# Two-layer gated graph propagation with layer normalisation and a hyperbolic linear map

A Trainium2 kernel in raw Bass, and a series of changes to it. Each change is traced through the code, then its result is given.

SP streams 128-row tiles of `adjT` into a ring of five slots in `A`. For most tiles ACT copies each half into a high part and DVE subtracts to get the low part; PE then accumulates three products per block in PSUM, while the tiles in `WHOLE` are multiplied unsplit. The first 144 tiles serve the first layer and, for some pairs, also the second; the remaining tiles finish the second layer in the row order `ROWS`. Row epilogues (gating, norms, tanh and log steps, normalisation) are hung at fixed half-tile places by `first_places` and `second_places`; SP issues their reloads and stores at fixed tiles of its own loading loop, or after it. Hand-written semaphores such as `hi`, `lo`, `used`, `res` and `res_stored` carry all ordering between the engines.

## The inputs

The reference program's inputs, by name, type and shape:

~~~text
x: float32 [6144, 128]
adj: float32 [6144, 6144]
L0_gnn_u: float32 [6144, 2]
L0_gnn_W1: float32 [128, 128]
L0_gnn_b1: float32 [128]
L0_gnn_W2: float32 [128, 128]
L0_gnn_b2: float32 [128]
L0_gnn_Wg: float32 [256, 128]
L0_gnn_bg: float32 [128]
L0_gnn_Wn: float32 [128, 2]
L0_gnn_bn: float32 [2]
L0_gnn_g_in: float32 [128]
L0_gnn_b_in: float32 [128]
L0_gnn_g_out: float32 [128]
L0_gnn_b_out: float32 [128]
L1_gnn_weight: float32 [128, 128]
L1_gnn_bias: float32 [128]
~~~

## The kernel

This version passes the check below. Parts that the changes do not touch are left out, as marked.

~~~python
from contextlib import ExitStack
import concourse.bass as bass
from concourse import mybir
F32 = mybir.dt.float32
F32R = mybir.dt.float32r
BF16 = mybir.dt.bfloat16
ALU = mybir.AluOpType
ACT = mybir.ActivationFunctionType
P = 128
BLK = 4
CW = BLK * P
GW = BLK * CW
HW = GW // 2
RING = 5
SPLITS = 4
AREA = 2 * CW
WHOLE_FIRST = {0: range(12)}
WHOLE_SECOND = ()
ADD_ON_PE = 4
SUBTRACT_ON_DVE = 4
ON_DVE_FROM = 11
LN_EPS = 1e-5
U_EPS = 1e-10
MIN_NORM = 1e-15
MIN_NORM2 = 1e-30
MAX_NORM = 0.996
ATANH_CLIP = 0.9999998807907104
ATANH_MAX_NORM = 3.1063027
SERIES_BELOW2 = 0.0025
def known(c):
    return max(0, c - 1 if c >= CLOSE else c - 2)
def first_layer_row(c, nch):
    both, single = list(range(known(c))), list(range(known(c), nch))
    out = []
    for k in range(nch):
        if (2 * (k + 1) * known(c) + nch) // (2 * nch) > (2 * k * known(c) + nch) // (2 * nch):
            out.append((c, both.pop(0), True, True))
        else:
            out.append((c, single.pop(0), True, False))
    return out
def second_layer(nch):
    a, b = nch - 2, nch - 1
    opening = ([(0, q) for q in range(a)] + [(1, q) for q in range(a)] + [(0, a), (1, a)]
               + [(2, q) for q in range(4)] + [(0, b)] + [(2, q) for q in range(4, 8)] + [(1, b)]
               + [(2, q) for q in range(8, nch)])
    rows, left = [0, 1, 2], list(range(3, nch))
    while left:
        rows.append(left.pop(0))
        if left:
            rows.append(left.pop())
    tiles = opening + [(c, q) for c in rows[3:] for q in range(known(c), nch)]
    return [(c, q, False, True) for c, q in tiles], rows
LATE = 6
STORE_AFTER = 15
RELOAD_AFTER = 4
CLOSE = 12
DVE_FIRST = {"m2m": (5, 0), "part": (4, 2), "gate": (3, 0), "q": (7, 0), "fuse": (9, 5), "stats1": (9, 7),
             "nm1": (10, 9), "resid": (10, 9), "curv0": (14, 3), "affine": (11, 10), "stats2": (13, 10),
             "curv1": (18, 13), "nm2": (14, 12), "curv2": (18, 13), "tc": (20, 15), "k": (20, 19), "beta": (22, 21),
             "xtl": (24, 22)}
ACT_FIRST = {"mx": (2, 0), "tq": (9, 2), "tanh": (9, 5), "y1": (13, 10), "x1": (19, 14), "x1t": (19, 21),
             "ln": (20, 16), "scale": (21, 21), "xth": (24, 23)}
PE_FIRST = {"l0": (2, 0), "tr": (14, 12), "mx": (21, 19)}
DVE_SECOND = {"take": 3, "floor": 7, "norms": 11, "add": 15, "mean": 18}
ACT_SECOND = {"relu": 7, "tanh": 14, "norm": 21}
PE_SECOND = {"turn": 2}
def split_homes(halves, nch):
    n2 = 2 * nch * nch
    pairs = {("ring", i): (0, n2 * 9) for i in range(SPLITS)}
    pairs.update({("early", i): (0, 2 * nch * (6 if i < 2 else 10)) for i in range(4)})
    pairs.update({("late", i): (n2, n2 * 9) for i in range(6)})
    free = {k: a for k, (a, b) in pairs.items()}
    home, wait, last = {}, {}, {}
    for m in halves:
        k = min((k for k in pairs if m < pairs[k][1]), key=lambda k: (free[k], k))
        home[m], wait[m] = k, free[k]
        free[k], last[k] = m + 1, m
    return home, wait, last
def build(nc, x, adjT, u, w1, b1, w2, b2, wg, bg, wn, bn, g_in, b_in, g_out, b_out, w_hyp, b_hyp, out):
    N = x.shape[0] * x.shape[1] // P
    NCH = N // CW
    NB = N // P
    assert NCH == 12
    again, ROWS = second_layer(NCH)
    TILES = [t for c in range(NCH) for t in first_layer_row(c, NCH)] + again
    NT = len(TILES)
    N2 = NCH * NCH
    ORDER = {c: o for o, c in enumerate(ROWS)}
    ENDS = [2 * (1 + max(n for n in range(N2, NT) if TILES[n][0] == c)) for c in ROWS]
    FIRST = {(c, l2): min(n for n, t in enumerate(TILES) if t[0] == c and t[3 if l2 else 2] and (n < N2 or known(c) == 0 or not l2))
             for c in range(NCH) for l2 in (False, True) if not l2 or known(c)}
    PART_ROWS = [c for c in range(NCH) if known(c)]
    LASTBOTH = {c: max(n for n in range(N2) if TILES[n][0] == c and TILES[n][3]) for c in PART_ROWS}
    START2 = {c: min(n for n in range(N2, NT) if TILES[n][0] == c) for c in range(NCH)}
    STOP2 = {c: max(n for n in range(N2, NT) if TILES[n][0] == c) for c in range(NCH)}
    WHOLE = {n for n, (c, q, l1, l2) in enumerate(TILES) if n < N2 and q in WHOLE_FIRST.get(c, ())
             or n >= N2 and q in WHOLE_SECOND}
    HALVES = [m for m in range(2 * NT) if m // 2 not in WHOLE]
    SPLIT_COUNT = {m: i + 1 for i, m in enumerate(HALVES)}
    HOME, FREE, LAST_USE = split_homes(HALVES, NCH)
    with ExitStack() as ctx:
        def sb(name, shape, dt=F32):
            return ctx.enter_context(nc.sbuf_tensor(name, shape, dt))
        A = sb("A", [P, RING, GW])
        AH = sb("AH", [P, SPLITS, HW], F32R)
        AL = sb("AL", [P, SPLITS, HW], F32R)
        FULL = sb("FULL", [P, 3, CW])
        XGH = sb("XGH", [P, N], F32R)
        XGL = sb("XGL", [P, N], F32R)
        XTH = sb("XTH", [P, N], F32R)
        XTL = sb("XTL", [P, N], F32R)
        PART = sb("PART", [P, len(PART_ROWS), CW])
        XR = sb("XR", [P, CW])
        XNT = sb("XNT", [P, CW])
        GB = sb("GB", [P, CW])
        TH = sb("TH", [P, CW])
        FU = sb("FU", [P, CW])
        X1 = sb("X1", [P, CW])
        X1T = sb("X1T", [P, CW])
        HY = sb("HY", [P, CW])
        JUNK = sb("JUNK", [P, 2 * CW], BF16)
        IW = sb("IW", [P, P + 2])
        ident = IW[:, 0:P]
        RX = sb("RX", [P, 2 * P])
        RS = sb("RS", [P, 3 * P])
        RM = sb("RM", [P, P + 1])
        GINC = sb("GINC", [P, 1])
        BINC = sb("BINC", [P, 1])
        GOUT = sb("GOUT", [P, P])
        BOUT = sb("BOUT", [P, P])
        HB = sb("HB", [P, P])
        HBC = sb("HBC", [P, 1])
        BNB = sb("BNB", [P, 2])
        BP = sb("BP", [P, CW], BF16)
        BR = sb("BR", [P, CW], BF16)
        ones = sb("ones", [P, P], BF16)
        NHALF = sb("NHALF", [P, 2 * BLK])
        NEG = sb("NEG", [P, BLK])
        B4 = PART[:, 0, :]
        WH = PART[:, 1, 0:P]
        U = sb("U", [P, NB * 2])
        LG = sb("LG", [P, 2, BLK, 2])
        TOP = sb("TOP", [P, 2, BLK])
        SM = sb("SM", [P, 2, BLK])
        GATE = sb("GATE", [P, NB])
        GATET = sb("GATET", [NB, P])
        BS = sb("BS", [P, BLK, 6])
        MVP = sb("MVP", [P, 3, BLK, 2])
        VP = sb("VP", [P, 3, BLK])
        RSP = sb("RSP", [P, 3, BLK])
        NMP = sb("NMP", [P, 3, BLK])
# ... lines 152 to 159 left out
        SR = sb("SR", [P, 2, 2 * BLK])
        SINV = sb("SINV", [P, 2, 2 * BLK])
        third = {n: sb("e_" + n, [P, 2, BLK]) for n in ("w", "nr", "t", "th", "rc", "cf", "coef", "v", "rs", "nm")}
        y2 = sb("y2", [P, 1])
        hbs = sb("hbs", [P, 5])
        PS = ctx.enter_context(nc.psum_tensor("PS", [P, 8, CW], F32))
        E = PS[:, 4:8, :]
        xnt_dram = nc.dram_tensor("xnt_scratch", [NCH * P, CW], F32).ap()
        gate_dram = nc.dram_tensor("gate_scratch", [NCH, CW], F32).ap()
        x1_dram = nc.dram_tensor("x1_scratch", [NCH * P, CW], F32).ap()
        S = {}
        for name in (
                "ld0", "ld1", "ld2", "ld3", "ld4", "ld5", "hi", "lo", "used",
                "xin0", "xin1", "xin2", "urow", "norm_vecs", "weights", "vecs", "const", "ident_ready",
                "gum1", "gum2", "gumbel", "pre_v", "pre_rs", "pre_nm", "pre_y", "pre_tr", "pre_xt", "pre_x",
                "gate_arg", "gate_exp", "gates", "xgf", "xgh", "xgl", "gate_tr", "gate_rows", "gate_stored",
                "xnt_stored0", "xnt_stored1", "epi_in",
                "hb_sq", "hb_norm", "hb_tanh", "hb_ready", "y2_ready", "rm_psum", "rm_ready", "wt_scaled", "bias_ready",
                "s1_gated", "l0_mm", "tanh", "v1", "rs1", "nm1", "y1", "v2", "rs2", "nm2", "x1_ready", "x1_stored",
                "x1_tr", "x1t", "mx", "sq1", "m2m", "minv", "q", "tq", "n8", "inv8", "tc", "lns", "alphabeta", "scaled",
                "h", "xth", "xtl", "part_saved",
                "s2_taken", "s2_tr", "coef", "relu", "sq3", "s2max", "s2inv", "n3", "th3", "x1_back", "v3", "rs3", "nm3", "res",
                "res_stored", "dve_link", "pool_link"):
            S[name] = ctx.enter_context(nc.semaphore("s_" + name))
        block = ctx.enter_context(nc.Block())
        class Link:
            def __init__(self, eng, s, nop=False):
                self.eng, self.s, self.nop, self.n = eng, s, nop, 0
            def __call__(self, ins):
                self.n += 1
                ins.then_inc(self.s, 1)
                self.eng.wait_ge(self.s, self.n)
                if self.nop:
                    self.eng.nop(nofuse=True)
        def wait_n(eng, name, value):
            if value > 0:
                eng.wait_ge(S[name], value)
        def b4(ap):
            return ap.rearrange("p (o d) -> p o d", o=1).to_broadcast([P, BLK, P])
        def v4(ap):
            return ap.rearrange("p (b d) -> p b d", b=BLK)
        def blk(t):
            return slice(t * P, (t + 1) * P)
        def xcols(c):
            return slice(c * CW, (c + 1) * CW)
        XIN = (XR, FU, GB)
        YB = (TH, X1)
        XNTB = (XNT, X1T)
        TAKEN = (GB, XNT)
        RELU = (TH, HY)
        RESULT = (XR, X1T, FU, X1)
        def tbank(k):
            return PS[:, 4 + 3 * (k % 2), :]
        def xbanks(k):
            return PS[:, 5:7, :] if k % 2 == 0 else PS[:, 2:4, :]
        def xcell(k, t):
            return xbanks(k)[:, t // 2, (t % 2) * (P + 2):(t % 2) * (P + 2) + P + 2]
        def xlogits(k):
            return xbanks(k)[:, :, 0:2 * (P + 2)].rearrange("p b (i c) -> p b i c", c=P + 2)[:, :, :, P:P + 2]
        def gate_cols(k):
            return slice(k * BLK, (k + 1) * BLK)
        def area(m, ring, first_features, second_features):
            kind, i = HOME[m]
            if kind == "ring":
                return ring[:, i, :]
            at, features = (i + 2, second_features) if kind == "early" else (i, first_features)
            return features[:, at * AREA:(at + 1) * AREA]
        def high(m):
            return area(m, AH, XGH, XTH)
        def low(m):
            return area(m, AL, XGL, XTL)
        def whole(q):
            return FULL[:, q % 3, :]
        def rows_at(c):
            front = c - 1 if 1 <= c <= NCH else None
            back = c - 2 if 2 <= c <= NCH + 1 else None
            return front, back
        def first_places(table):
            out = {}
            for c in range(1, NCH + 2):
                for event, after in table.items():
                    out.setdefault(2 * NCH * c + after[c > LATE], []).append((event, c))
            return out
        def second_places(table):
            out = {}
            for o, end in enumerate(ENDS):
                for event, after in table.items():
                    out.setdefault(end + after, []).append((event, o))
            return out
        def last_place(*tables):
            return max(max(t) for t in tables) + 1
        @block.sync
        def _(sp):
            def load_x(k):
                if k >= 3:
                    sp.wait_ge(S["pre_y"], k - 2)
                sp.dma_start(XIN[k % 3][:, :], x[k * P:(k + 1) * P, :]).then_inc(S[f"xin{k % 3}"], 16)
            def store_xnt(k):
                sp.wait_ge(S["pre_xt"], k + 1)
                sp.dma_start(xnt_dram[k * P:(k + 1) * P, :], XNTB[k % 2][:, :]).then_inc(S[f"xnt_stored{k % 2}"], 16)
            def load_a(n):
                c, q = TILES[n][:2]
                if n >= RING:
                    if n - RING in WHOLE:
                        sp.wait_ge(S["used"], 2 * (n - RING + 1))
                    else:
                        sp.wait_ge(S["lo"], SPLIT_COUNT[2 * (n - RING) + 1])
                row = (c * NCH + q) * P
                sp.dma_start(A[:, n % RING, :], adjT[row:row + P, :]).then_inc(S[f"ld{n % RING}"], 16)
            def load_front(f):
                wait_n(sp, "l0_mm", f)
                wait_n(sp, "v2", f)
                sp.dma_start(GB[:, :], gate_dram[f:f + 1, :].partition_broadcast(P)).then_inc(S["epi_in"], 16)
                sp.dma_start(XNT[:, :], xnt_dram[f * P:(f + 1) * P, :]).then_inc(S["epi_in"], 16)
                sp.dma_start(XR[:, :], x[f * P:(f + 1) * P, :]).then_inc(S["epi_in"], 16)
            def store_x1(f):
                sp.wait_ge(S["x1_ready"], f + 1)
                sp.dma_start(x1_dram[f * P:(f + 1) * P, :], X1[:, :]).then_inc(S["x1_stored"], 16)
            def reload(o):
                c = ROWS[o]
                if o == 0:
                    sp.wait_ge(S["x1_stored"], 16 * NCH)
                    sp.wait_ge(S["v2"], NCH)
                if o == 1:
                    sp.wait_ge(S["mx"], NCH)
                if o == 2:
                    sp.wait_ge(S["x1_ready"], NCH)
                if o == 3:
                    sp.wait_ge(S["x1_tr"], NCH)
                if o >= 4:
                    sp.wait_ge(S["res_stored"], 16 * (o - 3))
                sp.dma_start(RESULT[o % 4][:, :], x1_dram[c * P:(c + 1) * P, :]).then_inc(S["x1_back"], 16)
            def store(o):
                c = ROWS[o]
                sp.wait_ge(S["res"], o + 1)
                sp.dma_start(out[c * P:(c + 1) * P, :], RESULT[o % 4][:, :]).then_inc(S["res_stored"], 16)
            load_x(0)
            for t, v in ((GINC, g_in), (BINC, b_in)):
                sp.dma_start(t[:, :], v.rearrange("(p o) -> p o", o=1)).then_inc(S["norm_vecs"], 16)
            sp.dma_start(U[:, :], u).then_inc(S["urow"], 16)
            sp.dma_start(BNB[:, :], bn.partition_broadcast(P)).then_inc(S["urow"], 16)
            sp.dma_start(IW[:, P:P + 2], wn).then_inc(S["norm_vecs"], 16)
            load_x(1)
            load_x(2)
            load_a(0)
# ... lines 305 to 327 left out
            for n in range(NCH + 3, NT):
# ... lines 329 to 333 left out
                    sp.wait_ge(S["gate_stored"], 16)
                    sp.wait_ge(S["xnt_stored0"], 16 * (NCH // 2))
                    sp.wait_ge(S["xnt_stored1"], 16 * (NCH // 2))
                    load_front(0)
                if c >= 2 and c <= NCH + 1 and k == 0:
                    store_x1(c - 2)
                if 1 <= c < NCH and k == 10:
                    load_front(c)
                for o, end in enumerate(ENDS):
                    if n == end // 2 + STORE_AFTER:
                        store(o)
                    if n == end // 2 + RELOAD_AFTER:
                        reload(o)
                load_a(n)
            for o, end in enumerate(ENDS):
                if end // 2 + RELOAD_AFTER >= NT:
                    reload(o)
            for o, end in enumerate(ENDS):
                if end // 2 + STORE_AFTER >= NT:
                    store(o)
            sp.wait_ge(S["res_stored"], 16 * NCH)
        @block.gpsimd
        def _(pool):
            g = nc.gpsimd
            r = {k: v[:, :] for k, v in small.items()}
            link = Link(pool, S["pool_link"], nop=True)
            g.memset(ident, 0.0).then_inc(S["ident_ready"], 1)
            g.memset(ones[:, :], 1.0)
            g.memset(NHALF[:, :], -0.5)
            g.memset(NEG[:, :], -1.0)
# ... lines 364 to 368 left out
            def rstd_pre(k):
                pool.wait_ge(S["pre_v"], k + 1)
                pool.nop(nofuse=True)
                g.tensor_tensor(RSP[:, k % 3, :], VP[:, k % 3, :], NHALF[:, 0:BLK], ALU.pow).then_inc(S["pre_rs"], 1)
# ... lines 373 to 389 left out
            def pow_half(after, count, dst, src, done):
                pool.wait_ge(S[after], count)
                pool.nop(nofuse=True)
                g.tensor_tensor(dst, src, NHALF[:, 0:src.shape[-1]], ALU.pow).then_inc(S[done], 1)
            def first(event, c):
                front, back = rows_at(c)
                if event == "m2m" and back is not None:
                    pow_half("m2m", back + 1, r["minv"], r["m2m"], "minv")
                if event == "stats1" and front is not None:
                    pow_half("v1", front + 1, r["rs1"], r["v1"], "rs1")
                if event == "stats2" and front is not None:
                    pow_half("v2", front + 1, r["rs2"], r["v2"], "rs2")
                if event == "curv2":
                    part = slice(0 if front is not None else BLK, 2 * BLK if back is not None else BLK)
                    pow_half("n8", c, pair["inv"][:, part], pair["n"][:, part], "inv8")
            def second(event, o):
# ... lines 406 to 409 left out
                if event == "floor" and o < ON_DVE_FROM:
                    pool.wait_ge(S["sq3"], o + 1)
                    pool.nop(nofuse=True)
                    link(g.tensor_scalar(sr, sr, MIN_NORM2, None, ALU.max))
# ... lines 414 to 435 left out
        def _(act):
# ... lines 437 to 442 left out
            def normalize(k):
                act.wait_ge(S["pre_nm"], k + 1)
                wait_n(act, "pre_tr", k - 1)
                for t in range(BLK):
                    last = a.activation(YB[k % 2][:, blk(t)], XIN[k % 3][:, blk(t)], ACT.Identity,
                                        bias=NMP[:, k % 3, t:t + 1], scale=RSP[:, k % 3, t:t + 1])
                last.then_inc(S["pre_y"], 1)
            def transposed(k):
                if k == 0:
                    act.wait_ge(S["norm_vecs"], 48)
                act.wait_ge(S["pre_tr"], k + 1)
                wait_n(act, "pre_x", k - 1)
                wait_n(act, f"xnt_stored{k % 2}", 16 * (k // 2))
                a.activation(XNTB[k % 2][:, :], tbank(k), ACT.Identity, bias=BINC[:, 0:1],
                             scale=GINC[:, 0:1]).then_inc(S["pre_xt"], 1)
            def gate_exp(k):
                act.wait_ge(S["gate_arg"], k + 1)
                a.activation(LG[:, k % 2, :, :], LG[:, k % 2, :, :], ACT.Exp).then_inc(S["gate_exp"], 1)
            def gated(k):
                act.wait_ge(S["gates"], k + 1)
                wait_n(act, "used", 2 * (k - 2))
                wait_n(act, "xgl", k - 2)
                for t in range(BLK):
                    last = a.activation(whole(k)[:, blk(t)], xcell(k, t)[:, 0:P], ACT.Copy,
                                        scale=GATE[:, k * BLK + t:k * BLK + t + 1])
                last.then_inc(S["xgf"], 1)
            def gated_high(k):
                act.wait_ge(S["xgf"], k + 1)
                a.activation(XGH[:, xcols(k)], whole(k), ACT.Copy).then_inc(S["xgh"], 1)
            def split_high(m):
                n, h = m // 2, m % 2
                if n in WHOLE:
                    return
                if h == 0:
                    act.wait_ge(S[f"ld{n % RING}"], 16 * (n // RING + 1))
                wait_n(act, "used", FREE[m])
                a.activation(high(m), A[:, n % RING, h * HW:(h + 1) * HW], ACT.Copy).then_inc(S["hi"], 1)
            def hyp_setup(k):
                if k == 1:
                    act.wait_ge(S["vecs"], 128)
                    a.activation(JUNK[:, 0:P], HB[:, :], ACT.Square, accum_out=hbs[:, 0:1]).then_inc(S["hb_sq"], 1)
                if k == 4:
                    act.wait_ge(S["hb_norm"], 1)
                    a.activation(hbs[:, 4:5], hbs[:, 3:4], ACT.Tanh).then_inc(S["hb_tanh"], 1)
                if k == 7:
                    act.wait_ge(S["hb_ready"], 1)
                    a.activation(JUNK[:, 0:P], HB[:, :], ACT.Square, accum_out=y2[:, 0:1]).then_inc(S["y2_ready"], 1)
# ... lines 490 to 510 left out
            def first(event, c):
# ... lines 512 to 519 left out
                if event == "tq" and back is not None:
                    act.wait_ge(S["q"], back + 1)
                    a.activation(r["th"], r["q"], ACT.Tanh).then_inc(S["tq"], 1)
                if event == "tanh" and front is not None:
                    act.wait_ge(S["l0_mm"], front + 1)
                    a.activation(v4(TH[:, :]), E[:, :, P:2 * P], ACT.Tanh, scale=0.5).then_inc(S["tanh"], 1)
                if event == "y1" and front is not None:
                    act.wait_ge(S["nm1"], front + 1)
# ... lines 528 to 541 left out
                if event == "ln":
                    part = slice(0 if front is not None else BLK, 2 * BLK if back is not None else BLK)
                    act.wait_ge(S["tc"], c)
                    a.activation(pair["la"][:, part], pair["tc"][:, part], ACT.Ln, bias=1.0, scale=1.0)
# ... lines 546 to 551 left out
                if event == "xth" and back is not None and back not in WHOLE_SECOND:
                    act.wait_ge(S["h"], back + 1)
                    act.wait_ge(S["used"], 2 * NCH * back)
                    a.activation(XTH[:, xcols(back)], HY[:, :], ACT.Copy).then_inc(S["xth"], 1)
            def result(event, o):
                i = o % 2
                if event == "relu":
                    act.wait_ge(S["s2_tr"], o + 1)
                    if o == 1:
                        act.wait_ge(S["h"], NCH)
                    wait_n(act, "v3", o - 1)
                    a.activation(RELU[i][:, :], E[:, i, :], ACT.Relu).then_inc(S["relu"], 1)
                    for t in range(BLK):
                        a.activation(JUNK[:, blk(t)], E[:, i, blk(t)], ACT.Square, accum_out=SR[:, i, t:t + 1])
                    act.wait_ge(S["relu"], o + 1)
                    for t in range(BLK):
                        last = a.activation(JUNK[:, blk(BLK + t)], RELU[i][:, blk(t)], ACT.Square, accum_out=SR[:, i, BLK + t:BLK + t + 1])
                    last.then_inc(S["sq3"], 1)
                if event == "tanh":
                    act.wait_ge(S["n3"], o + 1)
                    a.activation(third["th"][:, i, :], third["t"][:, i, :], ACT.Tanh).then_inc(S["th3"], 1)
                if event == "norm":
                    act.wait_ge(S["nm3"], o + 1)
                    for t in range(BLK):
                        last = a.activation(RESULT[o % 4][:, blk(t)], RESULT[o % 4][:, blk(t)], ACT.Identity,
                                            bias=third["nm"][:, i, t:t + 1], scale=third["rs"][:, i, t:t + 1])
                    last.then_inc(S["res"], 1)
            act.wait_ge(S["rm_psum"], 1)
            a.activation(RM[:, :], PS[:, 4, 0:P + 1], ACT.Copy).then_inc(S["rm_ready"], 1)
            events, results = first_places(ACT_FIRST), second_places(ACT_SECOND)
            for m in range(2 * NCH, max(2 * NT, last_place(events, results))):
                if m < 2 * NT:
                    split_high(m)
                for event, c in events.get(m, []):
                    first(event, c)
                for event, o in results.get(m, []):
                    result(event, o)
        @block.vector
        def _(dve):
            v = nc.vector
            r = {k: t[:, :] for k, t in small.items()}
            link = Link(dve, S["dve_link"])
            dve.wait_ge(S["urow"], 32)
            v.tensor_scalar(U[:, :], U[:, :], U_EPS, 1.0, ALU.max, ALU.min).then_inc(S["gum1"], 1)
            def stats(src, mv, var, done):
                for t in range(BLK):
                    last = v.bn_stats(BS[:, t, :], src[:, blk(t)])
                link(last)
                dve.nop(nofuse=True)
                for t in range(BLK):
                    last = v.bn_aggr(mv[:, t, :], BS[:, t, :])
                link(last)
                v.tensor_scalar(var, mv[:, :, 1], LN_EPS, None, ALU.add).then_inc(S[done], 1)
            def neg_mean(mv, rs, nm, done):
                v.scalar_tensor_tensor(out=nm, in0=mv[:, :, 0], scalar=-1.0, in1=rs, op0=ALU.mult,
                                       op1=ALU.mult).then_inc(S[done], 1)
            def stats_pre(k):
                dve.wait_ge(S[f"xin{k % 3}"], 16 * (k // 3 + 1))
                wait_n(dve, "pre_rs", k - 2)
                stats(XIN[k % 3], MVP[:, k % 3, :, :], VP[:, k % 3, :], "pre_v")
            def neg_mean_pre(k):
                dve.wait_ge(S["pre_rs"], k + 1)
                wait_n(dve, "pre_y", k - 2)
                neg_mean(MVP[:, k % 3, :, :], RSP[:, k % 3, :], NMP[:, k % 3, :], "pre_nm")
            def gate_begin(k):
                lg, top = LG[:, k % 2, :, :], TOP[:, k % 2, :]
                dve.wait_ge(S["pre_x"], k + 1)
                link(v.tensor_tensor(lg.rearrange("p (b i) c -> p b i c", b=2), xlogits(k),
                                     U[:, k * 2 * BLK:(k + 1) * 2 * BLK].rearrange("p (b i c) -> p b i c", b=2, c=2), ALU.add))
                link(v.tensor_tensor(top, lg[:, :, 0], lg[:, :, 1], ALU.max))
                v.tensor_tensor(lg, lg, top.rearrange("p (b o) -> p b o", o=1).to_broadcast([P, BLK, 2]),
                                ALU.subtract).then_inc(S["gate_arg"], 1)
            def gate_end(k):
                lg, top, sm, gate = LG[:, k % 2, :, :], TOP[:, k % 2, :], SM[:, k % 2, :], GATE[:, gate_cols(k)]
                dve.wait_ge(S["gate_exp"], k + 1)
                link(v.tensor_tensor(sm, lg[:, :, 0], lg[:, :, 1], ALU.add))
                link(v.reciprocal(sm, sm))
                link(v.tensor_tensor(lg, lg, sm.rearrange("p (b o) -> p b o", o=1).to_broadcast([P, BLK, 2]), ALU.mult))
                link(v.tensor_tensor(top, lg[:, :, 1], lg[:, :, 0], ALU.is_gt))
                link(v.tensor_tensor(top, top, lg[:, :, 1], ALU.add))
                v.tensor_tensor(gate, top, lg[:, :, 1], ALU.subtract).then_inc(S["gates"], 1)
            def gated_low(k):
                dve.wait_ge(S["xgh"], k + 1)
                v.tensor_tensor(XGL[:, xcols(k)], whole(k), XGH[:, xcols(k)].bitcast(F32),
                                ALU.subtract).then_inc(S["xgl"], 1)
            def split_low(m):
                n, h = m // 2, m % 2
                if n in WHOLE:
                    return
                dve.wait_ge(S["hi"], SPLIT_COUNT[m])
                v.tensor_tensor(low(m), A[:, n % RING, h * HW:(h + 1) * HW], high(m).bitcast(F32),
                                ALU.subtract).then_inc(S["lo"], 1)
            def prepare():
                dve.wait_ge(S["weights"], 16 * 6)
                v.tensor_scalar(RX[:, 0:P], RX[:, 0:P], 0.5, None, ALU.mult)
                v.tensor_scalar(RS[:, 0:P], RS[:, 0:P], -0.5, None, ALU.mult).then_inc(S["wt_scaled"], 1)
                dve.wait_ge(S["vecs"], 128)
                dve.wait_ge(S["const"], 1)
                link(v.tensor_tensor(B4[:, 0:P], B4[:, 0:P], B4[:, 2 * P:3 * P], ALU.subtract))
                v.tensor_scalar(B4[:, 0:P], B4[:, 0:P], 0.5, None, ALU.mult)
                link(v.tensor_scalar(B4[:, 3 * P:], B4[:, 3 * P:], 0.5, None, ALU.mult))
                for row in (0, 32):
                    v.tensor_copy(BP[row:row + 1, :], B4[row:row + 1, :])
                    link(v.tensor_copy(BR[:, :], B4[:, :]))
                    link(v.tensor_tensor(B4[:, :], B4[:, :], BR[:, :], ALU.subtract))
                v.tensor_copy(BP[64:65, :], B4[64:65, :]).then_inc(S["bias_ready"], 1)
# ... lines 658 to 673 left out
            stats_pre(3)
            gate_begin(1)
            for k in range(NCH):
                if k + 3 < NCH:
                    neg_mean_pre(k + 3)
                if k + 1 < NCH:
                    gate_end(k + 1)
                if k + 4 < NCH:
                    stats_pre(k + 4)
                gated_low(k)
                if k + 2 < NCH:
                    gate_begin(k + 2)
            prepare()
            def curvature(stage, back):
                if stage == 0:
                    dve.wait_ge(S["tq"], back + 1)
                    if back == 0:
                        dve.wait_ge(S["y2_ready"], 1)
                    v.scalar_tensor_tensor(out=r["rsc"], in0=r["th"], scalar=MAX_NORM, in1=r["minv"], op0=ALU.min, op1=ALU.mult)
                    link(v.tensor_scalar(r["tq"], r["th"], MAX_NORM, None, ALU.min))
                    v.tensor_tensor(r["x2"], r["tq"], r["tq"], ALU.mult)
                    link(v.scalar_tensor_tensor(out=r["w"], in0=r["rsc"], scalar=2.0, in1=r["pxy"], op0=ALU.mult, op1=ALU.mult))
                    v.tensor_scalar(r["uu"], r["w"], 1.0, None, ALU.add)
                    v.tensor_scalar(r["a"], r["w"], 1.0, y2[:, 0:1], ALU.add, ALU.add)
                    link(v.tensor_scalar(r["b"], r["x2"], -1.0, 1.0, ALU.mult, ALU.add))
                if stage == 1:
                    v.scalar_tensor_tensor(out=r["den"], in0=r["x2"], scalar=y2[:, 0:1], in1=r["uu"], op0=ALU.mult, op1=ALU.add)
                    v.tensor_tensor(r["ax"], r["a"], r["x2"], ALU.mult)
                    v.tensor_tensor(r["ra"], r["a"], r["rsc"], ALU.mult)
                    v.scalar_tensor_tensor(out=r["bb"], in0=r["b"], scalar=y2[:, 0:1], in1=r["b"], op0=ALU.mult, op1=ALU.mult)
                    link(v.tensor_tensor(r["bw"], r["b"], r["w"], ALU.mult))
                    v.tensor_scalar(r["den"], r["den"], MIN_NORM, None, ALU.max)
                    link(v.tensor_tensor(r["num"], r["ax"], r["bw"], ALU.add))
                    v.reciprocal(r["den"], r["den"])
                    link(v.tensor_tensor(r["num"], r["num"], r["a"], ALU.mult))
                if stage == 2:
                    link(v.tensor_tensor(r["num"], r["num"], r["bb"], ALU.add))
                    link(v.tensor_tensor(r["num"], r["num"], r["den"], ALU.mult))
                    link(v.tensor_tensor(r["num"], r["num"], r["den"], ALU.mult))
                    return v.tensor_scalar(pair["n"][:, BLK:], r["num"], MIN_NORM2, None, ALU.max)
            def first(event, c):
                front, back = rows_at(c)
                part = slice(0 if front is not None else BLK, 2 * BLK if back is not None else BLK)
                p8 = {k: t[:, part] for k, t in pair.items()}
                if event == "m2m" and back is not None:
                    dve.wait_ge(S["sq1"], back + 1)
                    v.tensor_scalar(r["m2m"], r["m2"], MIN_NORM2, None, ALU.max).then_inc(S["m2m"], 1)
                if event == "part" and c - 1 in PART_ROWS:
                    dve.wait_ge(S["used"], 2 * (LASTBOTH[c - 1] + 1))
                    v.tensor_copy(PART[:, PART_ROWS.index(c - 1), :],
                                  PS[:, 2 + (c - 1) % 2, :]).then_inc(S["part_saved"], 1)
                if event == "gate" and front is not None:
                    dve.wait_ge(S["used"], 2 * NCH * c)
                    dve.wait_ge(S["epi_in"], 48 * (front + 1))
                    v.tensor_tensor(GB[:, :], PS[:, front % 2, :], GB[:, :], ALU.mult).then_inc(S["s1_gated"], 1)
# ... lines 729 to 732 left out
                if event == "fuse" and front is not None:
                    dve.wait_ge(S["tanh"], front + 1)
                    link(v.scalar_tensor_tensor(out=v4(FU[:, :]), in0=v4(TH[:, :]), scalar=1.0, in1=E[:, :, 0:P],
                                                op0=ALU.add, op1=ALU.mult))
# ... lines 737 to 793 left out
                if event == "beta" and back is not None:
                    dst = whole(back) if back in WHOLE_SECOND else HY
                    if back in WHOLE_SECOND:
                        dve.wait_ge(S["used"], 2 * N2)
                    for t in range(BLK):
                        dve.wait_ge(S["scaled"], BLK * back + t + 1)
# ... lines 800 to 806 left out
            def result(event, o):
                i, c = o % 2, ROWS[o]
                e = {k: t[:, i, :] for k, t in third.items()}
                if event == "take":
                    dve.wait_ge(S["used"], ENDS[o])
                    wait_n(dve, "s2_tr", o - 1)
                    acc = PS[:, o % 4, :]
# ... lines 814 to 817 left out
                if event == "floor" and o >= ON_DVE_FROM:
                    dve.wait_ge(S["sq3"], o + 1)
                    v.tensor_scalar(SR[:, i, :], SR[:, i, :], MIN_NORM2, None, ALU.max).then_inc(S["s2max"], 1)
                if event == "norms" and o >= ON_DVE_FROM:
# ... lines 822 to 842 left out
                if event == "mean":
                    dve.wait_ge(S["rs3"], o + 1)
                    wait_n(dve, "res", o - 1)
                    neg_mean(MV3[:, i, :, :], e["rs"], e["nm"], "nm3")
            events, results = first_places(DVE_FIRST), second_places(DVE_SECOND)
# ... lines 848 to 855 left out
        def _(pe):
# ... lines 857 to 859 left out
            def transposes(k):
                pe.wait_ge(S["pre_y"], k + 1)
                wait_n(pe, "pre_xt", k - 1)
                for t in range(BLK):
                    last = p.transpose(tbank(k)[:, blk(t)], YB[k % 2][:, blk(t)], ident)
                last.then_inc(S["pre_tr"], 1)
            def rows_and_logits(k):
                pe.wait_ge(S["pre_xt"], k + 1)
                wait_n(pe, "xgf", k - 1)
                for t in range(BLK):
                    last = p.matmul(xcell(k, t), XNTB[k % 2][:, blk(t)], IW[:, :], start=True, stop=True)
                last.then_inc(S["pre_x"], 1)
            def product(acc, hi, lo, q, t, m, start, stop):
                st = slice(q * CW + t * P, q * CW + (t + 1) * P)
                if m // 2 in WHOLE:
                    return p.matmul(acc, whole(q)[:, blk(t)], A[:, m // 2 % RING, t * CW:(t + 1) * CW], start=start, stop=stop)
                mv = slice((t % 2) * CW, (t % 2 + 1) * CW)
                p.matmul(acc, hi[:, st], high(m)[:, mv], start=start, stop=False)
                p.matmul(acc, hi[:, st], low(m)[:, mv], start=False, stop=False)
                return p.matmul(acc, lo[:, st], high(m)[:, mv], start=False, stop=stop)
            def half(m):
                n, h = m // 2, m % 2
# ... lines 882 to 887 left out
                if l2 and h == 0:
                    if n in WHOLE:
                        pe.wait_ge(S["h"], q + 1)
                    else:
                        pe.wait_ge(S["xtl"], q + 1)
                    if l1 and n == FIRST[c, True] and c - 2 in PART_ROWS:
                        pe.wait_ge(S["part_saved"], PART_ROWS.index(c - 2) + 1)
                    if not l1 and n == START2[c]:
                        o = ORDER[c]
                        if o < 2:
                            pe.wait_ge(S["s1_gated"], NCH - 1 + o)
                        elif o < 4:
                            pe.wait_ge(S["part_saved"], len(PART_ROWS) - 3 + o)
                        else:
                            pe.wait_ge(S["s2_taken"], o - 3)
                if l1 and k == 0 and h == 0 and c >= 2:
                    pe.wait_ge(S["s1_gated"], c - 1)
                if n not in WHOLE:
                    pe.wait_ge(S["lo"], SPLIT_COUNT[m])
                elif h == 0:
                    pe.wait_ge(S[f"ld{n % RING}"], 16 * (n // RING + 1))
                for t in (2 * h, 2 * h + 1):
                    if l1:
                        last = product(PS[:, c % 2, :], XGH, XGL, q, t, m, k == 0 and t == 0, k == NCH - 1 and t == BLK - 1)
                        if l2:
                            last = product(PS[:, 2 + c % 2, :], XTH, XTL, q, t, m, n == FIRST[c, True] and t == 0,
                                           n == LASTBOTH[c] and t == BLK - 1)
                    else:
                        last = product(PS[:, ORDER[c] % 4, :], XTH, XTL, q, t, m, n == START2[c] and t == 0,
                                       n == STOP2[c] and t == BLK - 1)
                last.then_inc(S["used"], 1)
            transposes(0)
            transposes(1)
# ... lines 921 to 974 left out
            def turn(o):
                i = o % 2
                pe.wait_ge(S["s2_taken"], o + 1)
                if o < 2:
                    pe.wait_ge(S["sq1"], NCH)
                else:
                    pe.wait_ge(S["sq3"], o - 1)
                for t in range(BLK):
                    last = p.transpose(E[:, i, blk(t)], TAKEN[i][:, blk(t)], ident)
                last.then_inc(S["s2_tr"], 1)
# ... lines 985 to 992 left out
_INS = ["x", "adjT", "u", "w1", "b1", "w2", "b2", "wg", "bg", "wn", "bn", "g_in", "b_in", "g_out", "b_out",
        "w_hyp", "b_hyp"]
def kernel(**inputs):
# ... lines 996 to 1012 left out
    for name in _INS:
        a = np.ascontiguousarray(host[name])
        arrays[f"in_{name}_dram"] = a
        args.append(nc.dram_tensor(f"in_{name}_dram", a.shape, mybir.dt.from_np(a.dtype), kind="ExternalInput").ap())
    args.append(nc.dram_tensor("out_0_dram", (nch * P, CW), F32, kind="ExternalOutput").ap())
# ... lines 1018 to 1022 left out
~~~

## The check

Each version is built for the chip and then run in the instruction-level simulator with its race detector on. The run must end, and the outputs must be finite and agree with the reference within bounds. A version can fail by a data race (a PSUM bank conflict among them), a semaphore race, a deadlock, NaN or inf, wrong values, a read of memory that it has not written, or a refusal by the build. The simulator fills memory that was never written with NaN and refuses most reads of bytes that still belong to an earlier tile.

## Change 1, to the kernel above

~~~diff
--- before.py
+++ after.py
@@ -29,11 +29,15 @@
 SERIES_BELOW2 = 0.0025
 def known(c):
     return max(0, c - 1 if c >= CLOSE else c - 2)
+def joins(c):
+    return known(c) + (c >= LAST_TILE_FROM)
 def first_layer_row(c, nch):
-    both, single = list(range(known(c))), list(range(known(c), nch))
+    both, single = list(range(joins(c))), list(range(joins(c), nch))
     out = []
     for k in range(nch):
-        if (2 * (k + 1) * known(c) + nch) // (2 * nch) > (2 * k * known(c) + nch) // (2 * nch):
+        last = c >= LAST_TILE_FROM and k == nch - 1
+        if last or len(both) > joins(c) - known(c) and (
+                (2 * (k + 1) * known(c) + nch) // (2 * nch) > (2 * k * known(c) + nch) // (2 * nch)) or not single:
             out.append((c, both.pop(0), True, True))
         else:
             out.append((c, single.pop(0), True, False))
@@ -48,12 +52,12 @@
         rows.append(left.pop(0))
         if left:
             rows.append(left.pop())
-    tiles = opening + [(c, q) for c in rows[3:] for q in range(known(c), nch)]
+    tiles = opening + [(c, q) for c in rows[3:] for q in range(joins(c), nch)]
     return [(c, q, False, True) for c, q in tiles], rows
 LATE = 6
-STORE_AFTER = 15
 RELOAD_AFTER = 4
 CLOSE = 12
+LAST_TILE_FROM = 7
 DVE_FIRST = {"m2m": (5, 0), "part": (4, 2), "gate": (3, 0), "q": (7, 0), "fuse": (9, 5), "stats1": (9, 7),
              "nm1": (10, 9), "resid": (10, 9), "curv0": (14, 3), "affine": (11, 10), "stats2": (13, 10),
              "curv1": (18, 13), "nm2": (14, 12), "curv2": (18, 13), "tc": (20, 15), "k": (20, 19), "beta": (22, 21),
@@ -62,7 +66,7 @@
              "ln": (20, 16), "scale": (21, 21), "xth": (24, 23)}
 PE_FIRST = {"l0": (2, 0), "tr": (14, 12), "mx": (21, 19)}
 DVE_SECOND = {"take": 3, "floor": 7, "norms": 11, "add": 15, "mean": 18}
-ACT_SECOND = {"relu": 7, "tanh": 14, "norm": 21}
+ACT_SECOND = {"relu": 7, "tanh": 14, "norm": 21, "store": 22}
 PE_SECOND = {"turn": 2}
 def split_homes(halves, nch):
     n2 = 2 * nch * nch
@@ -179,7 +183,7 @@
                 "x1_tr", "x1t", "mx", "sq1", "m2m", "minv", "q", "tq", "n8", "inv8", "tc", "lns", "alphabeta", "scaled",
                 "h", "xth", "xtl", "part_saved",
                 "s2_taken", "s2_tr", "coef", "relu", "sq3", "s2max", "s2inv", "n3", "th3", "x1_back", "v3", "rs3", "nm3", "res",
-                "res_stored", "dve_link", "pool_link"):
+                "res_stored0", "res_stored1", "res_stored2", "res_stored3", "dve_link", "pool_link"):
             S[name] = ctx.enter_context(nc.semaphore("s_" + name))
         block = ctx.enter_context(nc.Block())
         class Link:
@@ -287,12 +291,8 @@
                 if o == 3:
                     sp.wait_ge(S["x1_tr"], NCH)
                 if o >= 4:
-                    sp.wait_ge(S["res_stored"], 16 * (o - 3))
+                    sp.wait_ge(S[f"res_stored{o % 4}"], 16 * (o // 4))
                 sp.dma_start(RESULT[o % 4][:, :], x1_dram[c * P:(c + 1) * P, :]).then_inc(S["x1_back"], 16)
-            def store(o):
-                c = ROWS[o]
-                sp.wait_ge(S["res"], o + 1)
-                sp.dma_start(out[c * P:(c + 1) * P, :], RESULT[o % 4][:, :]).then_inc(S["res_stored"], 16)
             load_x(0)
             for t, v in ((GINC, g_in), (BINC, b_in)):
                 sp.dma_start(t[:, :], v.rearrange("(p o) -> p o", o=1)).then_inc(S["norm_vecs"], 16)
@@ -340,18 +340,14 @@
                 if 1 <= c < NCH and k == 10:
                     load_front(c)
                 for o, end in enumerate(ENDS):
-                    if n == end // 2 + STORE_AFTER:
-                        store(o)
                     if n == end // 2 + RELOAD_AFTER:
                         reload(o)
                 load_a(n)
             for o, end in enumerate(ENDS):
                 if end // 2 + RELOAD_AFTER >= NT:
                     reload(o)
-            for o, end in enumerate(ENDS):
-                if end // 2 + STORE_AFTER >= NT:
-                    store(o)
-            sp.wait_ge(S["res_stored"], 16 * NCH)
+            for i in range(4):
+                sp.wait_ge(S[f"res_stored{i}"], 16 * NCH // 4)
         @block.gpsimd
         def _(pool):
             g = nc.gpsimd
@@ -576,6 +572,10 @@
                         last = a.activation(RESULT[o % 4][:, blk(t)], RESULT[o % 4][:, blk(t)], ACT.Identity,
                                             bias=third["nm"][:, i, t:t + 1], scale=third["rs"][:, i, t:t + 1])
                     last.then_inc(S["res"], 1)
+                if event == "store":
+                    c = ROWS[o]
+                    act.wait_ge(S["res"], o + 1)
+                    act.dma_start(out[c * P:(c + 1) * P, :], RESULT[o % 4][:, :]).then_inc(S[f"res_stored{o % 4}"], 16)
             act.wait_ge(S["rm_psum"], 1)
             a.activation(RM[:, :], PS[:, 4, 0:P + 1], ACT.Copy).then_inc(S["rm_ready"], 1)
             events, results = first_places(ACT_FIRST), second_places(ACT_SECOND)
@@ -680,9 +680,9 @@
                     gate_end(k + 1)
                 if k + 4 < NCH:
                     stats_pre(k + 4)
-                gated_low(k)
                 if k + 2 < NCH:
                     gate_begin(k + 2)
+                gated_low(k)
             prepare()
             def curvature(stage, back):
                 if stage == 0:
~~~

The change gives each row from `LAST_TILE_FROM` on a final tile shared by both layers, moves the result stores to the scalar queue with four `res_stored` semaphores, and runs `gate_begin` before `gated_low`. Two things are to be checked: whether DVE and ACT can signal `xtl` for that tile without progress from the PE waiting on it, and whether `TILES` covers every second-layer pair exactly once.

For row `c` from 7 on, the last tile has `q = c - 2` and first half 24c + 22. `xtl` stands at DVE place 24c + 22 and `xth` at ACT place 24c + 23, where `split_high` waits for `used` at no more than 24c + 20, because the four ring slots are always candidates. PE gives that before it waits, so no circle forms. `last` and `not single` empty both lists, and `range(joins(c), nch)` supplies the rest: each pair occurs once.

Rows 7 to 11 are now a tile shorter. `ENDS[3]` is 382; row 11 has two tiles, so `ENDS[4]` is 386. ACT runs "relu" for o = 3 at 389 and for o = 4 at 393, both writing `JUNK[:, blk(t)]`; "tanh" for o = 3 comes at 396.

The first Squares carry no increment; the first ACT increments behind them are `sq3` and then `hi` of half 390. At 393 ACT waits for `s2_tr` and `v3`; `turn(4)` needs `sq3` at 3, "take" stands at 389, and `split_high(393)` needs `used` at most 390. All reach back to `split_high(389)`, ahead of those Squares; the self-wait on `relu` covers nothing after the Relu. The writes are unordered. No printed line reads `JUNK`, so by the printed lines the outputs do not depend on that order.

Verdict: it fails with a data race.

Result: the version failed with a data race.

~~~text
RaceCondition: Single-core race (core 0)
WRITE(JUNK) without proper synchronization with prior op WRITE(JUNK) which is Activation instruction #842, but this WRITE is only synchronized with Activation instructions through #841.
Prior Instruction I-2972 : ACT Activation out=[dt.bfloat16@JUNK_set:[[1024, 128], [1, 128]], dt.float32@SR_set+8:[[16, 128], [1, 1]]] in=[dt.float32@PS_set+2560:[[4096, 128], [1, 128]], 0, 1, 0] func=ActivationFunctionType.Square 
Current Instruction I-2994 : ACT Activation out=[dt.bfloat16@JUNK_set:[[1024, 128], [1, 128]], dt.float32@SR_set:[[16, 128], [1, 1]]] in=[dt.float32@PS_set+2048:[[4096, 128], [1, 128]], 0, 1, 0] func=ActivationFunctionType.Square 
~~~

## Change 2, to the kernel above

~~~diff
--- before.py
+++ after.py
@@ -62,7 +62,7 @@
              "ln": (20, 16), "scale": (21, 21), "xth": (24, 23)}
 PE_FIRST = {"l0": (2, 0), "tr": (14, 12), "mx": (21, 19)}
 DVE_SECOND = {"take": 3, "floor": 7, "norms": 11, "add": 15, "mean": 18}
-ACT_SECOND = {"relu": 7, "tanh": 14, "norm": 21}
+ACT_SECOND = {"relu": 7, "tanh": 14, "norm": 21, "store": 22}
 PE_SECOND = {"turn": 2}
 def split_homes(halves, nch):
     n2 = 2 * nch * nch
@@ -169,7 +169,8 @@
         x1_dram = nc.dram_tensor("x1_scratch", [NCH * P, CW], F32).ap()
         S = {}
         for name in (
-                "ld0", "ld1", "ld2", "ld3", "ld4", "ld5", "hi", "lo", "used",
+                "ld0a", "ld0b", "ld1a", "ld1b", "ld2a", "ld2b", "ld3a", "ld3b", "ld4a", "ld4b",
+                "hi", "lo", "used",
                 "xin0", "xin1", "xin2", "urow", "norm_vecs", "weights", "vecs", "const", "ident_ready",
                 "gum1", "gum2", "gumbel", "pre_v", "pre_rs", "pre_nm", "pre_y", "pre_tr", "pre_xt", "pre_x",
                 "gate_arg", "gate_exp", "gates", "xgf", "xgh", "xgl", "gate_tr", "gate_rows", "gate_stored",
@@ -259,13 +260,15 @@
                 sp.dma_start(xnt_dram[k * P:(k + 1) * P, :], XNTB[k % 2][:, :]).then_inc(S[f"xnt_stored{k % 2}"], 16)
             def load_a(n):
                 c, q = TILES[n][:2]
-                if n >= RING:
-                    if n - RING in WHOLE:
-                        sp.wait_ge(S["used"], 2 * (n - RING + 1))
-                    else:
-                        sp.wait_ge(S["lo"], SPLIT_COUNT[2 * (n - RING) + 1])
                 row = (c * NCH + q) * P
-                sp.dma_start(A[:, n % RING, :], adjT[row:row + P, :]).then_inc(S[f"ld{n % RING}"], 16)
+                for h, name in enumerate("ab"):
+                    if n >= RING:
+                        if n - RING in WHOLE:
+                            sp.wait_ge(S["used"], 2 * (n - RING) + h + 1)
+                        else:
+                            sp.wait_ge(S["lo"], SPLIT_COUNT[2 * (n - RING) + h])
+                    sp.dma_start(A[:, n % RING, h * HW:(h + 1) * HW],
+                                 adjT[row:row + P, h * HW:(h + 1) * HW]).then_inc(S[f"ld{n % RING}{name}"], 16)
             def load_front(f):
                 wait_n(sp, "l0_mm", f)
                 wait_n(sp, "v2", f)
@@ -473,8 +476,7 @@
                 n, h = m // 2, m % 2
                 if n in WHOLE:
                     return
-                if h == 0:
-                    act.wait_ge(S[f"ld{n % RING}"], 16 * (n // RING + 1))
+                act.wait_ge(S[f"ld{n % RING}{'ab'[h]}"], 16 * (n // RING + 1))
                 wait_n(act, "used", FREE[m])
                 a.activation(high(m), A[:, n % RING, h * HW:(h + 1) * HW], ACT.Copy).then_inc(S["hi"], 1)
             def hyp_setup(k):
@@ -904,8 +906,8 @@
                     pe.wait_ge(S["s1_gated"], c - 1)
                 if n not in WHOLE:
                     pe.wait_ge(S["lo"], SPLIT_COUNT[m])
-                elif h == 0:
-                    pe.wait_ge(S[f"ld{n % RING}"], 16 * (n // RING + 1))
+                else:
+                    pe.wait_ge(S[f"ld{n % RING}{'ab'[h]}"], 16 * (n // RING + 1))
                 for t in (2 * h, 2 * h + 1):
                     if l1:
                         last = product(PS[:, c % 2, :], XGH, XGL, q, t, m, k == 0 and t == 0, k == NCH - 1 and t == BLK - 1)
~~~

The change loads each tile of `A` as two halves with one semaphore each, and lists a "store" place in `ACT_SECOND`. Two things are to be checked: whether every reader of a half of `A[:, n % RING, :]` has finished by the `lo` or `used` count at which `load_a` refills it, and whether `split_high` and `half` wait on the semaphore of the half they read.

A half is `HW` = 1024 columns. In a split tile its readers are `split_high` and `split_low`; `split_low` waits for `hi` at `SPLIT_COUNT[m]` and then adds one to `lo`. `load_a` waits for `lo` at `SPLIT_COUNT[2 * (n - RING) + h]`, the count of that same half, so both reads are over. `WHOLE` is tiles 0 to 11; there PE reads blocks 2h and 2h + 1 of 512 columns and adds one to `used`, giving `2 * (n - RING) + h + 1`. MATMULs complete in program order, as the Trainium skill's TensorE page states, so that increment covers both blocks.

`split_high` waits on `ld{n % RING}{'ab'[h]}` for each half at `16 * (n // RING + 1)`, and `half` does so for whole tiles. The next load on that semaphore follows the `lo` or `used` count behind this wait, so one load per semaphore is in flight.

Half b's refill wait is the old whole-tile wait, and half a's is earlier, so SP blocks on nothing later. ACT's `result` has no branch for "store", which emits nothing; SP still calls `store(o)`.

Verdict: it passes the check.

Result: the version passed the check.

## Change 3, on top of change 2

~~~diff
--- before.py
+++ after.py
@@ -51,7 +51,6 @@
     tiles = opening + [(c, q) for c in rows[3:] for q in range(known(c), nch)]
     return [(c, q, False, True) for c, q in tiles], rows
 LATE = 6
-STORE_AFTER = 15
 RELOAD_AFTER = 4
 CLOSE = 12
 DVE_FIRST = {"m2m": (5, 0), "part": (4, 2), "gate": (3, 0), "q": (7, 0), "fuse": (9, 5), "stats1": (9, 7),
@@ -292,10 +291,6 @@
                 if o >= 4:
                     sp.wait_ge(S["res_stored"], 16 * (o - 3))
                 sp.dma_start(RESULT[o % 4][:, :], x1_dram[c * P:(c + 1) * P, :]).then_inc(S["x1_back"], 16)
-            def store(o):
-                c = ROWS[o]
-                sp.wait_ge(S["res"], o + 1)
-                sp.dma_start(out[c * P:(c + 1) * P, :], RESULT[o % 4][:, :]).then_inc(S["res_stored"], 16)
             load_x(0)
             for t, v in ((GINC, g_in), (BINC, b_in)):
                 sp.dma_start(t[:, :], v.rearrange("(p o) -> p o", o=1)).then_inc(S["norm_vecs"], 16)
@@ -343,17 +338,12 @@
                 if 1 <= c < NCH and k == 10:
                     load_front(c)
                 for o, end in enumerate(ENDS):
-                    if n == end // 2 + STORE_AFTER:
-                        store(o)
                     if n == end // 2 + RELOAD_AFTER:
                         reload(o)
                 load_a(n)
             for o, end in enumerate(ENDS):
                 if end // 2 + RELOAD_AFTER >= NT:
                     reload(o)
-            for o, end in enumerate(ENDS):
-                if end // 2 + STORE_AFTER >= NT:
-                    store(o)
             sp.wait_ge(S["res_stored"], 16 * NCH)
         @block.gpsimd
         def _(pool):
@@ -578,6 +568,10 @@
                         last = a.activation(RESULT[o % 4][:, blk(t)], RESULT[o % 4][:, blk(t)], ACT.Identity,
                                             bias=third["nm"][:, i, t:t + 1], scale=third["rs"][:, i, t:t + 1])
                     last.then_inc(S["res"], 1)
+                if event == "store":
+                    c = ROWS[o]
+                    act.wait_ge(S["res"], o + 1)
+                    act.dma_start(out[c * P:(c + 1) * P, :], RESULT[o % 4][:, :]).then_inc(S["res_stored"], 16)
             act.wait_ge(S["rm_psum"], 1)
             a.activation(RM[:, :], PS[:, 4, 0:P + 1], ACT.Copy).then_inc(S["rm_ready"], 1)
             events, results = first_places(ACT_FIRST), second_places(ACT_SECOND)
~~~

The change moves the result stores from the sync queue to the scalar queue, at the "store" place, keeping the one `res_stored` semaphore. Two things are to be checked: whether `res_stored` at `16 * (o - 3)` proves that store `o - 4` has finished reading `RESULT[o % 4]`, and whether ACT reaches that store without needing tiles that SP loads after `reload(o)`.

Store `o` stands at ACT place `ENDS[o] + 22`. With `ENDS` starting 342, 352, 360, stores 0, 1 and 2 are issued at 364, 374 and 382; each waits for `res`, none for another store's completion. `reload(4)` stands at tile 388 // 2 + 4 = 198. Just before it, `load_a(197)` waited for `lo` of half 385, hence for `split_high(385)`, which ACT issues after store 2. So when SP waits for 16, three stores adding 16 each can be in flight, none of them issued by SP.

The Trainium skill's DMA page says that the engines of a DMA post their increments separately, and that DMAs in flight on one semaphore fill each other's counts. Eight engines through stores 0 and 1 make 16 while the other eight still read `XR` for store 0.

Place 364 needs tile 182, and SP has loaded through 197. For every later `o`, `ENDS[o] - ENDS[o - 4]` is at least 46 where 16 suffices, so ACT reaches its store. The fault is the count: SP can start overwriting `XR`, which is `RESULT[0]`, under store 0.

Verdict: it fails with a semaphore race.

Result: the version failed with a semaphore race.

~~~text
SemaphoreRace: SP (I-995) waits for semaphore $197 s_res_stored >= 16, which can be met by Activation (I-3534) (incremented it to 16) and also by Activation (I-3618) (incremented it to 48): on hardware the wait may pass after either.
~~~

## Change 4, to the kernel above

~~~diff
--- before.py
+++ after.py
@@ -51,7 +51,6 @@
     tiles = opening + [(c, q) for c in rows[3:] for q in range(known(c), nch)]
     return [(c, q, False, True) for c, q in tiles], rows
 LATE = 6
-STORE_AFTER = 15
 RELOAD_AFTER = 4
 CLOSE = 12
 DVE_FIRST = {"m2m": (5, 0), "part": (4, 2), "gate": (3, 0), "q": (7, 0), "fuse": (9, 5), "stats1": (9, 7),
@@ -62,7 +61,7 @@
              "ln": (20, 16), "scale": (21, 21), "xth": (24, 23)}
 PE_FIRST = {"l0": (2, 0), "tr": (14, 12), "mx": (21, 19)}
 DVE_SECOND = {"take": 3, "floor": 7, "norms": 11, "add": 15, "mean": 18}
-ACT_SECOND = {"relu": 7, "tanh": 14, "norm": 21}
+ACT_SECOND = {"relu": 7, "tanh": 14, "norm": 21, "store": 22}
 PE_SECOND = {"turn": 2}
 def split_homes(halves, nch):
     n2 = 2 * nch * nch
@@ -179,7 +178,7 @@
                 "x1_tr", "x1t", "mx", "sq1", "m2m", "minv", "q", "tq", "n8", "inv8", "tc", "lns", "alphabeta", "scaled",
                 "h", "xth", "xtl", "part_saved",
                 "s2_taken", "s2_tr", "coef", "relu", "sq3", "s2max", "s2inv", "n3", "th3", "x1_back", "v3", "rs3", "nm3", "res",
-                "res_stored", "dve_link", "pool_link"):
+                "res_stored0", "res_stored1", "res_stored2", "res_stored3", "dve_link", "pool_link"):
             S[name] = ctx.enter_context(nc.semaphore("s_" + name))
         block = ctx.enter_context(nc.Block())
         class Link:
@@ -287,12 +286,8 @@
                 if o == 3:
                     sp.wait_ge(S["x1_tr"], NCH)
                 if o >= 4:
-                    sp.wait_ge(S["res_stored"], 16 * (o - 3))
+                    sp.wait_ge(S[f"res_stored{o % 4}"], 16 * (o // 4))
                 sp.dma_start(RESULT[o % 4][:, :], x1_dram[c * P:(c + 1) * P, :]).then_inc(S["x1_back"], 16)
-            def store(o):
-                c = ROWS[o]
-                sp.wait_ge(S["res"], o + 1)
-                sp.dma_start(out[c * P:(c + 1) * P, :], RESULT[o % 4][:, :]).then_inc(S["res_stored"], 16)
             load_x(0)
             for t, v in ((GINC, g_in), (BINC, b_in)):
                 sp.dma_start(t[:, :], v.rearrange("(p o) -> p o", o=1)).then_inc(S["norm_vecs"], 16)
@@ -340,18 +335,14 @@
                 if 1 <= c < NCH and k == 10:
                     load_front(c)
                 for o, end in enumerate(ENDS):
-                    if n == end // 2 + STORE_AFTER:
-                        store(o)
                     if n == end // 2 + RELOAD_AFTER:
                         reload(o)
                 load_a(n)
             for o, end in enumerate(ENDS):
                 if end // 2 + RELOAD_AFTER >= NT:
                     reload(o)
-            for o, end in enumerate(ENDS):
-                if end // 2 + STORE_AFTER >= NT:
-                    store(o)
-            sp.wait_ge(S["res_stored"], 16 * NCH)
+            for i in range(4):
+                sp.wait_ge(S[f"res_stored{i}"], 16 * NCH // 4)
         @block.gpsimd
         def _(pool):
             g = nc.gpsimd
@@ -576,6 +567,10 @@
                         last = a.activation(RESULT[o % 4][:, blk(t)], RESULT[o % 4][:, blk(t)], ACT.Identity,
                                             bias=third["nm"][:, i, t:t + 1], scale=third["rs"][:, i, t:t + 1])
                     last.then_inc(S["res"], 1)
+                if event == "store":
+                    c = ROWS[o]
+                    act.wait_ge(S["res"], o + 1)
+                    act.dma_start(out[c * P:(c + 1) * P, :], RESULT[o % 4][:, :]).then_inc(S[f"res_stored{o % 4}"], 16)
             act.wait_ge(S["rm_psum"], 1)
             a.activation(RM[:, :], PS[:, 4, 0:P + 1], ACT.Copy).then_inc(S["rm_ready"], 1)
             events, results = first_places(ACT_FIRST), second_places(ACT_SECOND)
~~~

The change issues the result stores from ACT at a "store" place and replaces `res_stored` with four semaphores, one per `RESULT` slot. Two things are to be checked: whether ACT can reach store `o - 4` with only the tiles that SP loads before `reload(o)`, and whether `16 * (o // 4)` on `res_stored{o % 4}` is reached exactly when store `o - 4` completes.

Store `o - 4` stands at ACT place `ENDS[o - 4] + 22`, which needs tiles up to `ENDS[o - 4] // 2 + 11`. For o = 4 to 10 those tiles are 182, 187, 191, 202, 205, 215 and 219; the matching `reload(o)` stands before tile 198, 208, 212, 221, 226, 234 and 240. `reload(11)` follows the whole loop, and store 7 needs tile 228. SP has therefore issued every tile ACT needs before it blocks, and the circle stays open.

`res_stored{i}` is fed by stores i, i + 4 and i + 8 only. `reload(o)` waits for 16 when o is 4 to 7 and 32 when o is 8 to 11, the full sum through store `o - 4`. Store `o` cannot add early: up to o = 10, ACT must first split tiles loaded after `reload(o)`, and for 11 the row being normalised and stored is what `reload(11)` fetches, which the unchanged epilogue already had to await. One store per semaphore is in flight, so the full count means that store's reads of `RESULT[o % 4]` are over.

The closing waits ask each semaphore for `16 * NCH // 4` = 48, three stores of 16.

Verdict: it passes the check.

Result: the version passed the check.
